# Context quantisation in phase A: bf16 rounding steps, first-batch rounding subtract moved from the pool engine to the vector engine, and an earlier split of the first shared weight chunk

A Trainium2 kernel in raw Bass, reviewed for correctness before it was run.

## The reference

~~~python
import numpy as np
import jax
import jax.numpy as jnp
def _softmax(x, axis=-1):
    return jax.nn.softmax(x, axis=axis)
def _gelu(x):
    return jax.nn.gelu(x, approximate=True)
def _silu(x):
    return jax.nn.silu(x)
def _sigmoid(x):
    return jax.nn.sigmoid(x)
def _layernorm(x, axis=-1, eps=1e-05):
    m = jnp.mean(x, axis=axis, keepdims=True)
    v = jnp.var(x, axis=axis, keepdims=True)
    return (x - m) / jnp.sqrt(v + eps)
def _scatter_add(tgt, idx, src, axis=0):
    return tgt.at[idx].add(src)
def _segment_sum(src, seg, n):
    return jax.ops.segment_sum(src, seg, n)
kernel_name = 'mk_xattn_ffn_d1_seqx_r2_4ff449'
def setup_inputs(seed: int=0):
    np.random.seed(seed)
    _w = jnp.asarray
    def _rec_inputs():
        import jax
        import jax.numpy as jnp
        _rk = jax.random.key(seed)
        x = -7.109e-05 + 0.9999 * jax.random.normal(jax.random.fold_in(_rk, 1), (4, 1024, 1024), jnp.float32)
        _lenS = 1024 - jax.random.randint(jax.random.fold_in(_rk, 7), (4,), 0, max(1, 1024 // 4) + 1, jnp.int32)
        _lenS2 = 1024 - jax.random.randint(jax.random.fold_in(_rk, 8), (4,), 0, max(1, 1024 // 4) + 1, jnp.int32)
        _ctx_2048P = jax.random.normal(jax.random.fold_in(_rk, 11), (4, 16, 1024), jnp.float32)
        _ctx_2048c = jax.random.dirichlet(jax.random.fold_in(_rk, 511), 0.3 * jnp.ones((16,), jnp.float32), (4, 1024))
        _ctx_2048t = jnp.einsum('bsk,bkd->bsd', _ctx_2048c, _ctx_2048P)
        _ctx_2048t = _ctx_2048t * jax.lax.rsqrt(jnp.mean(jnp.square(_ctx_2048t)) + 1e-12) * 0.953939
        ctx_2048 = -3.05549e-07 + 0.0199987 * (_ctx_2048t + 0.3 * jax.random.normal(jax.random.fold_in(_rk, 611), (4, 1024, 1024), jnp.float32))
        return (x, ctx_2048)
    x, ctx_2048 = _rec_inputs()
    def _L0_xattn_setup():
        import jax, jax.numpy as jnp
        import numpy as np
        FP8_MAX = 448.0
        ACT_EPS = 0.0001
        W_EPS = 1e-06
        BLK = 128
        def quant_dequant_act_1x128(x):
            E, M, K = x.shape
            xb = x.reshape(E, M, K // BLK, BLK)
            amax = jnp.max(jnp.abs(xb), axis=-1, keepdims=True)
            safe = jnp.maximum(amax, ACT_EPS)
            q = (xb * (FP8_MAX / safe)).astype(jnp.float8_e4m3fn)
            return (q.astype(jnp.float32) * (safe / FP8_MAX)).reshape(E, M, K)
        def quant_dequant_weight_128x128(w):
            E, N, K = w.shape
            wb = w.reshape(E, N // BLK, BLK, K // BLK, BLK)
            amax = jnp.max(jnp.abs(wb), axis=(2, 4), keepdims=True)
            safe = jnp.maximum(amax, W_EPS)
            q = (wb * (FP8_MAX / safe)).astype(jnp.float8_e4m3fn)
            return (q.astype(jnp.float32) * (safe / FP8_MAX)).reshape(E, N, K)
        key = jax.random.key(seed)
        kx, kw = jax.random.split(key)
        E, M, K, N = (8, 2048, 1024, 1024)
        x = jax.random.normal(kx, (E, M, K), dtype=jnp.float32)
        weight = jax.random.normal(kw, (E, N, K), dtype=jnp.float32) * 0.02
        return {'x': x, 'weight': weight}
    _L0_xattn_all = _L0_xattn_setup()
    _L0_xattn_in = {k: v for k, v in _L0_xattn_all.items() if k in ()}
    del _L0_xattn_all
    def _L0_ffn_setup():
        import jax, jax.numpy as jnp
        import numpy as np
        B, S, H = (2, 1024, 1024)
        E, G, TKG, K = (32, 8, 4, 8)
        I, SI = (512, 1024)
        ROUTED_SCALE = 2.5
        def _moe_forward(hidden_states, router_w, router_bias, w_gate, w_up, w_down, sw_gate, sw_up, sw_down):
            x = hidden_states.reshape(-1, H)
            T = x.shape[0]
            logits = x.astype(jnp.float32) @ router_w.astype(jnp.float32)
            scores = jax.nn.sigmoid(logits)
            scores_grouped = (scores + router_bias).reshape(T, G, E // G)
            top2, _ = jax.lax.top_k(scores_grouped, 2)
            group_scores = top2.sum(-1)
            _, top_groups = jax.lax.top_k(group_scores, TKG)
            mask = jnp.ones((T, G), bool).at[jnp.arange(T)[:, None], top_groups].set(False)
            masked = jnp.where(mask[:, :, None], 0.0, scores_grouped).reshape(T, E)
            _, top_k_index = jax.lax.top_k(masked, K)
            tkw = jnp.take_along_axis(scores, top_k_index, axis=-1)
            tkw = tkw / tkw.sum(-1, keepdims=True)
            tkw = (tkw * ROUTED_SCALE).astype(hidden_states.dtype)
            flat_idx = top_k_index.reshape(-1)
            sort_idx = jnp.argsort(flat_idx)
            xs = jnp.repeat(x, K, axis=0)[sort_idx]
            group_sizes = jnp.bincount(flat_idx, length=E).astype(jnp.int32)
            gate = jax.lax.ragged_dot(xs, w_gate, group_sizes)
            up = jax.lax.ragged_dot(xs, w_up, group_sizes)
            down = jax.lax.ragged_dot(jax.nn.silu(gate) * up, w_down, group_sizes)
            unsort = jnp.argsort(sort_idx)
            routed = (down[unsort].reshape(T, K, H) * tkw[..., None]).sum(axis=1)
            shared = jax.nn.silu(x @ sw_gate) * (x @ sw_up) @ sw_down
            return (routed + shared).reshape(hidden_states.shape)
        key = jax.random.key(seed)
        ks = jax.random.split(key, 9)
        def w(k, shape, fan_in):
            return jax.random.normal(k, shape, jnp.float32) / np.float32(np.sqrt(fan_in))
        return dict(hidden_states=jax.random.normal(ks[0], (B, S, H), jnp.float32), router_w=w(ks[1], (H, E), H), router_bias=jnp.zeros((E,), jnp.float32), w_gate=w(ks[2], (E, H, I), H), w_up=w(ks[3], (E, H, I), H), w_down=w(ks[4], (E, I, H), I), sw_gate=w(ks[5], (H, SI), H), sw_up=w(ks[6], (H, SI), H), sw_down=w(ks[7], (SI, H), SI))
    _L0_ffn_all = _L0_ffn_setup()
    _L0_ffn_in = {k: v for k, v in _L0_ffn_all.items() if k in ('router_w', 'router_bias', 'w_gate', 'w_up', 'w_down', 'sw_gate', 'sw_up', 'sw_down')}
    del _L0_ffn_all
    return {'x': x, 'ctx_2048': ctx_2048, 'L0_ffn_router_w': _L0_ffn_in['router_w'], 'L0_ffn_router_bias': _L0_ffn_in['router_bias'], 'L0_ffn_w_gate': _L0_ffn_in['w_gate'], 'L0_ffn_w_up': _L0_ffn_in['w_up'], 'L0_ffn_w_down': _L0_ffn_in['w_down'], 'L0_ffn_sw_gate': _L0_ffn_in['sw_gate'], 'L0_ffn_sw_up': _L0_ffn_in['sw_up'], 'L0_ffn_sw_down': _L0_ffn_in['sw_down']}
def reference(x, ctx_2048, L0_ffn_router_w, L0_ffn_router_bias, L0_ffn_w_gate, L0_ffn_w_up, L0_ffn_w_down, L0_ffn_sw_gate, L0_ffn_sw_up, L0_ffn_sw_down):
    import jax
    import jax.numpy as jnp
    def _L0_xattn_ref(x, weight):
        import jax, jax.numpy as jnp
        import numpy as np
        FP8_MAX = 448.0
        ACT_EPS = 0.0001
        W_EPS = 1e-06
        BLK = 128
        def quant_dequant_act_1x128(x):
            E, M, K = x.shape
            xb = x.reshape(E, M, K // BLK, BLK)
            amax = jnp.max(jnp.abs(xb), axis=-1, keepdims=True)
            safe = jnp.maximum(amax, ACT_EPS)
            q = (xb * (FP8_MAX / safe)).astype(jnp.float8_e4m3fn)
            return (q.astype(jnp.float32) * (safe / FP8_MAX)).reshape(E, M, K)
        def quant_dequant_weight_128x128(w):
            E, N, K = w.shape
            wb = w.reshape(E, N // BLK, BLK, K // BLK, BLK)
            amax = jnp.max(jnp.abs(wb), axis=(2, 4), keepdims=True)
            safe = jnp.maximum(amax, W_EPS)
            q = (wb * (FP8_MAX / safe)).astype(jnp.float8_e4m3fn)
            return (q.astype(jnp.float32) * (safe / FP8_MAX)).reshape(E, N, K)
        xq = quant_dequant_act_1x128(x)
        wq = quant_dequant_weight_128x128(weight)
        return jnp.einsum('emk,enk->emn', xq, wq)
    def _L0_ffn_ref(hidden_states, router_w, router_bias, w_gate, w_up, w_down, sw_gate, sw_up, sw_down):
        import jax, jax.numpy as jnp
        import numpy as np
        B, S, H = (2, 1024, 1024)
        E, G, TKG, K = (32, 8, 4, 8)
        I, SI = (512, 1024)
        ROUTED_SCALE = 2.5
        def _moe_forward(hidden_states, router_w, router_bias, w_gate, w_up, w_down, sw_gate, sw_up, sw_down):
            x = hidden_states.reshape(-1, H)
            T = x.shape[0]
            logits = x.astype(jnp.float32) @ router_w.astype(jnp.float32)
            scores = jax.nn.sigmoid(logits)
            scores_grouped = (scores + router_bias).reshape(T, G, E // G)
            top2, _ = jax.lax.top_k(scores_grouped, 2)
            group_scores = top2.sum(-1)
            _, top_groups = jax.lax.top_k(group_scores, TKG)
            mask = jnp.ones((T, G), bool).at[jnp.arange(T)[:, None], top_groups].set(False)
            masked = jnp.where(mask[:, :, None], 0.0, scores_grouped).reshape(T, E)
            _, top_k_index = jax.lax.top_k(masked, K)
            tkw = jnp.take_along_axis(scores, top_k_index, axis=-1)
            tkw = tkw / tkw.sum(-1, keepdims=True)
            tkw = (tkw * ROUTED_SCALE).astype(hidden_states.dtype)
            flat_idx = top_k_index.reshape(-1)
            sort_idx = jnp.argsort(flat_idx)
            xs = jnp.repeat(x, K, axis=0)[sort_idx]
            group_sizes = jnp.bincount(flat_idx, length=E).astype(jnp.int32)
            gate = jax.lax.ragged_dot(xs, w_gate, group_sizes)
            up = jax.lax.ragged_dot(xs, w_up, group_sizes)
            down = jax.lax.ragged_dot(jax.nn.silu(gate) * up, w_down, group_sizes)
            unsort = jnp.argsort(sort_idx)
            routed = (down[unsort].reshape(T, K, H) * tkw[..., None]).sum(axis=1)
            shared = jax.nn.silu(x @ sw_gate) * (x @ sw_up) @ sw_down
            return (routed + shared).reshape(hidden_states.shape)
        return _moe_forward(hidden_states, router_w, router_bias, w_gate, w_up, w_down, sw_gate, sw_up, sw_down)
    x = x + _L0_xattn_ref(_layernorm(x, axis=-1), ctx_2048)
    x = x + _L0_ffn_ref(_layernorm(x, axis=-1), L0_ffn_router_w, L0_ffn_router_bias, L0_ffn_w_gate, L0_ffn_w_up, L0_ffn_w_down, L0_ffn_sw_gate, L0_ffn_sw_up, L0_ffn_sw_down)
    return x
_drawn_inputs = setup_inputs
def setup_inputs(seed=0):
    import zlib
    import numpy as np
    out = dict(_drawn_inputs(seed))
    spreads = {'L0_ffn_router_bias': (0.0, 0.1)}
    factors = {}
    for name, (base, spread) in spreads.items():
        noise = np.random.default_rng([zlib.crc32(name.encode()), seed]).standard_normal(out[name].shape)
        drawn = base * np.exp(spread * noise) if base else spread * noise
        out[name] = jnp.asarray(drawn.astype(out[name].dtype))
    for name, factor in factors.items():
        out[name] = (out[name] * factor).astype(out[name].dtype)
    return out
~~~

## The kernel before

This version passed the check below.

Parts that the change does not touch are left out, as marked.

~~~python
import concourse.bass as bass
from concourse import mybir
from contextlib import ExitStack
F32 = mybir.dt.float32
F32R = mybir.dt.float32r
BF16 = mybir.dt.bfloat16
I32 = mybir.dt.int32
U32 = mybir.dt.uint32
ALU = mybir.AluOpType
ACT = mybir.ActivationFunctionType
AX_X = mybir.AxisListType.X
RMAX = bass.bass_isa.ReduceOp.max
P = 128
B, S, H = 4, 1024, 1024
T = B * S
TT = T // P
BT = S // P
KB = H // P
E, G, TOPG, TOPK = 32, 8, 4, 8
EG = E // G
I = 512
IB = I // P
SH = 2
LN_EPS, ACT_EPS, W_EPS, FP8_MAX = 1e-5, 1e-4, 1e-6, 448.0
ROUTED_SCALE = 2.5
SHT = SH * TT
RT = (T * TOPK + (P - 1) * E) // P + 1
NT = SHT + RT
LT = NT + 3
NE = SH + E
CH = KB * I
PARTS = 4
CP = CH // PARTS
MT = 3 * P
MAGIC = 1.5 * 2.0 ** 23
LOG2E, LN2_HI, LN2_LO = 1.4426950408889634, 0.693145751953125, 1.42860677e-06
EXP_C = [1.0, 1 / 2, 1 / 6, 1 / 24, 1 / 120, 1 / 720, 1 / 5040]
TAKEN = -3.0e38
ROUTE_STEPS = 20
COUNT_TILE = 14
COUNT_PAIR = COUNT_TILE // 2
assert NT % 2 == 0 and NT <= MT - 1 and IB * H == CH
def xattn_moe_program(nc, x, ctx_in, router_w, router_b, w_gate, w_up, w_down, sw_gate, sw_up, sw_down, out):
    x_rows = x.rearrange("b s h -> (b s) h")
    ctx_rows = ctx_in.rearrange("b s h -> (b s) h")
    tokens = nc.dram_tensor("tokens", [T + P, H], F32, kind="Internal").ap()
    slots = nc.dram_tensor("slots", [P * LT, 2], I32, kind="Internal").ap()
    tile_sets = nc.dram_tensor("tile_sets", [2, MT], I32, kind="Internal").ap()
    with ExitStack() as stack:
        def sb(name, shape, dt=F32):
            return stack.enter_context(nc.sbuf_tensor(name, shape, dt))
        def sem(name):
            return stack.enter_context(nc.semaphore(name))
# ... lines 54 to 98 left out
        bank = [stack.enter_context(nc.psum_tensor(f"bank{n}", [P, 512], F32)) for n in range(8)]
# ... lines 100 to 168 left out
        s_y = sem("s_y")
        block = stack.enter_context(nc.Block())
        v3 = lambda ap, a, b: ap.rearrange("p (a b) -> p a b", a=a, b=b)
        ctxT_hi = w_hi.rearrange("p c n -> p (c n)")[:, CH:CH + KB * S].rearrange("p (k n) -> p k n", k=KB)
        ctxT_lo = w_lo.rearrange("p c n -> p (c n)")[:, CH:CH + KB * S].rearrange("p (k n) -> p k n", k=KB)
        wide = lambda n: scr[:, n, :]
        NP = TT * TOPK
        slot_f = scr[:, 4, 0:NP].rearrange("p (i k) -> p i k", k=TOPK)
        slot_rows = scr[:, 4, NP:2 * NP].bitcast(I32)
        picks = scr[:, 4, 2 * NP:4 * NP].bitcast(I32).rearrange("p (n two) -> p n two", two=2)
        slot_i = scr[:, 0, 0:2 * NP].bitcast(I32).rearrange("p (a n) -> p a n", a=2)
        raw_rows = w_raw.rearrange("p c n -> p (c n)").rearrange("p (r n) -> p r n", n=H)
        cin = raw_rows[:, 0:4, :].rearrange("p r n -> p (r n)")
        xin = raw_rows[:, 4:8, :].rearrange("p r n -> p (r n)")
        quot = [raw_rows[:, 8 + n, :] for n in range(2)]
        step = raw_rows[:, 10, :]
        cstep = raw_rows[:, 11, :]
        cq = sel_e
        qT = scr[:, 3:7, :].rearrange("p r n -> p (r n)").bitcast(BF16)
        def ring(buf, t):
            at = ((t.q * 2 + t.off % 4) % 4) * H
            return buf[:, bass.ds(at, H)]
        class At:
            def __init__(self, b, q, off):
                self.bv, self.bo = b
                self.q, self.off = q, off
                self.n = off % 2
            def lag(self, n):
                return At((self.bv, self.bo), self.q, self.off - n)
            def next_batch(self):
                return At((self.bv, self.bo + 1), self.q, self.off)
            def real(self):
                return not isinstance(self.bv, int) or 0 <= self.bo * BT + self.off < TT
            def count(self, per=1, more=0):
                return self.bv * (BT * per) + self.q * (2 * per) + ((self.bo * BT + self.off) * per + more)
            def half(self, per, more=0):
                return self.bv * (BT // 2 * per) + self.q * per + ((self.bo * (BT // 2) + self.off // 2) * per + more)
            def batch(self, per, more=0):
                return self.bv * per + ((self.bo + self.off // BT) * per + more)
            def within(self, per):
                return self.q * (2 * per) + (self.off % BT) * per
        def after(eng, s, n):
            if not isinstance(n, int) or n > 0:
                eng.wait_ge(s, n)
        def phase_a(eng, step_of):
            def batch(b):
                for j in range(4):
                    step_of(At(b, 0, j))
                with eng.Fori(0, 2) as q:
                    step_of(At(b, q, 4))
                    step_of(At(b, q, 5))
            batch((0, -1))
            batch((0, 0))
            with eng.Fori(0, B - 2) as b:
                batch((b, 1))
            batch((0, B - 1))
            for j in range(4):
                step_of(At((0, B), 0, j))
        @block.sync
        def _(sp):
            sp.dma_start(rw[:], router_w.rearrange("(k p) e -> p k e", p=P)).then_inc(s_rw, 16)
            sp.dma_start(bias[:], router_b.partition_broadcast(P)).then_inc(s_rw, 16)
            def loads(t):
                c = t.next_batch()
                if c.real():
                    after(sp, s_cround, c.count(1, -3))
                    sp.sem_inc(s_passed)
                    after(sp, s_cin[c.n], c.half(16))
                    sp.sem_inc(s_passed)
                    sp.dma_start(ring(cin, c), ctx_rows[bass.ds(c.count(P), P), :]).then_inc(s_cin[c.n], 16)
                if t.real():
                    after(sp, s_x1, t.count(1, -3))
                    sp.sem_inc(s_passed)
                    after(sp, s_xin[t.n], t.half(16))
                    sp.sem_inc(s_passed)
                    sp.dma_start(ring(xin, t), x_rows[bass.ds(t.count(P), P), :]).then_inc(s_xin[t.n], 16)
            phase_a(sp, loads)
            def chunk(c, s):
                return w_raw[:, c, :].rearrange("p (k n) -> p k n", n=s)
            for s in range(SH):
                for c, src in enumerate((sw_gate, sw_up, sw_down)):
                    if s == 0:
                        sp.wait_ge(*((s_cround, TT), (s_x1, TT), (s_qT, 2 * TT))[c])
                    else:
                        sp.wait_ge(s_wlo, PARTS * (3 * (s - 1) + c + 1))
                    if c < 2:
                        sp.dma_start(chunk(c, I), src[:, s * I:(s + 1) * I].rearrange("(k p) n -> p k n", p=P)).then_inc(s_raw[c], 16)
                    else:
                        sp.dma_start(chunk(c, H), src[s * I:(s + 1) * I, :].rearrange("(k p) n -> p k n", p=P)).then_inc(s_raw[c], 16)
            with sp.Fori(0, E) as e:
                for c, src in enumerate((w_gate, w_up, w_down)):
                    sp.wait_ge(s_wlo, e * (3 * PARTS) + PARTS * (3 * (SH - 1) + c + 1))
                    rows = src.rearrange("e k n -> (e k) n")[bass.ds(e * src.shape[1], src.shape[1]), :]
                    sp.dma_start(chunk(c, src.shape[2]), rows.rearrange("(k p) n -> p k n", p=P)).then_inc(s_raw[c], 16)
        @block.gpsimd
        def _(pool):
# ... lines 265 to 286 left out
            pool.affine_select(out=tri[:], in_=tri[:], compare_op=ALU.is_gt, fill=0.0,
                               base=0, pattern=[[1, P]], channel_multiplier=-1).then_inc(s_const, 1)
            pool.dma_start(slots.rearrange("(p t) two -> p (t two)", p=P), scr[:, 1, 0:2 * LT].bitcast(I32)).then_inc(s_init, 16)
            pool.dma_start(tokens[T:T + P, :], wide(0)).then_inc(s_init, 16)
            pool.dma_start(out[T:T + P, :], wide(0)).then_inc(s_init, 16)
            pool.wait_ge(s_init, 48)
            def pool_step(t):
                c = t.next_batch()
                if c.real():
                    pool.wait_ge(s_amax, c.count(1, 1))
                    after(pool, s_cinv, c.count(1, -1))
                    pool.sem_inc(s_passed)
                    pool.partition_all_reduce(amax_all[c.n][:], amax_c[:], P, RMAX).then_inc(s_amax_all, 1)
                c = c.lag(1)
                if c.real():
                    row = ring(cin, c)
                    pool.wait_ge(s_cstep, c.count(1, 1))
                    pool.sem_inc(s_passed)
                    pool.tensor_tensor(row, row, cstep, ALU.add).then_inc(s_csum, 1)
                    pool.wait_ge(s_csum, c.count(1, 1))
                    after(pool, s_cT, c.count(1))
                    pool.sem_inc(s_passed)
                    pool.tensor_tensor(cq[:], row, cstep, ALU.subtract).then_inc(s_cround, 1)
                z = t.lag(3)
                if z.real():
                    pool.wait_ge(s_norm, z.count(1, 1))
                    pool.sem_inc(s_passed)
                    pool.dma_start(tokens[bass.ds(z.count(P), P), :], wide(1)).then_inc(s_norm_st, 16)
                if t.real():
                    pool.wait_ge(s_scaled, t.count(1, 1))
                    pool.tensor_tensor(quot[t.n], quot[t.n], step, ALU.add).then_inc(s_zq, 1)
                    pool.wait_ge(s_zq, t.count(1, 1))
                    pool.tensor_tensor(quot[t.n], quot[t.n], step, ALU.subtract).then_inc(s_round, 1)
                z = t.lag(2)
                if z.real():
                    pool.wait_ge(s_x1, z.count(1, 1))
                    pool.sem_inc(s_passed)
                    pool.dma_start(out[bass.ds(z.count(P), P), :], row_out_t[z.n]).then_inc(s_x1_st[z.n], 16)
            phase_a(pool, pool_step)
            slot_tiles = slots.rearrange("(p t) two -> p t two", p=P)
            def load_idx(dst, t, done):
                pool.dma_start(dst[:], slot_tiles[:, bass.ds(t, 1), :].rearrange("p t two -> p (t two)")).then_inc(done, 16)
            def gather(n):
                pool.indirect_dma_start(out=row_in_t[n], out_offset=None, in_=tokens[:, :],
                                        in_offset=bass.IndirectOffsetOnAxis(ap=idx_g[n][:, 0:1].bitcast(U32), axis=0)).then_inc(s_gath[n], 16)
            def tile_step(it, n):
                pool.wait_ge(s_idx_g[n], it * 16 + 32)
                pool.wait_ge(s_xT, it * 4 + (2 * n + 2))
                pool.sem_inc(s_passed)
                gather(n)
                pool.wait_ge(s_gath[1 - n], it * 16 + (16 + 16 * n))
# ... lines 338 to 348 left out
                pool.indirect_dma_start(out=out[:, :], out_offset=bass.IndirectOffsetOnAxis(ap=idx_s[n][:, 0:1].bitcast(U32), axis=0),
                                        in_=row_out_t[n], in_offset=None, compute_op=ALU.add).then_inc(s_add[n], 16)
                pool.wait_ge(s_add[n], it * 16 + 16)
                pool.sem_inc(s_passed)
# ... lines 353 to 375 left out
            with pool.Fori(0, TT // 2) as i:
                for h in range(2):
                    after(pool, s_slot_st, i * (32 * TOPK) + h * (16 * TOPK))
                    pool.tensor_copy(stage_rows[:], slot_rows[:, bass.ds(i * (2 * TOPK) + h * TOPK, TOPK)]).then_inc(s_stage, 1)
                    pool.tensor_copy(stage_picks[:], picks.rearrange("p n two -> p (n two)")[:, bass.ds(i * (4 * TOPK) + h * (2 * TOPK), 2 * TOPK)]).then_inc(s_stage, 1)
                    pool.wait_ge(s_stage, i * 4 + (2 * h + 2))
                    pool.sem_inc(s_passed)
                    for k in range(TOPK):
                        pool.indirect_dma_start(out=slots[:, :], out_offset=bass.IndirectOffsetOnAxis(ap=stage_rows[:, k:k + 1].bitcast(U32), axis=0),
                                                in_=stage_picks[:, 2 * k:2 * k + 2], in_offset=None).then_inc(s_slot_st, 16)
                    tile_step(i + first, h)
            with pool.Fori(first + TT // 2, SHT // 2 - 2) as it:
                for n in range(2):
                    tile_step(it, n)
            pool.wait_ge(s_slot_st, 16 * TOPK * TT)
            pairs = pool.value_load(pairs_i[0:1, 0:1], min_val=SHT // 2 + 1, max_val=NT // 2)
            with pool.Fori(SHT // 2 - 2, NT // 2) as it:
                with pool.If(it < pairs):
                    for n in range(2):
                        tile_step(it, n)
            for s, more in ((s_add[0], 0), (s_add[1], 0), (s_idx_g[0], 32), (s_idx_g[1], 16), (s_idx_s[0], 16), (s_idx_s[1], 16), (s_gath[0], 16), (s_gath[1], 16)):
                pool.wait_ge(s, pairs * 16 + more)
                pool.sem_inc(s_passed)
        @block.scalar
        def _(act):
            def root(k, t):
                act.wait_ge(s_var[k], t.count(1, 1))
                act.activation(sd[k][:], sm[k][:, 0:1], ACT.Sqrt).then_inc(s_sqrt[k], 1)
            def context_hi(t, h):
                after(act, s_prod, t.batch(2 * BT, h - 1))
                after(act, s_cqT, t.batch(BT, BT // 2 * (h + 1)))
                for k in range(KB):
                    for i in range(4 * h, 4 * h + 4):
                        ins = act.activation(ctxT_hi[:, k, i * P:(i + 1) * P], qT[:, (i * KB + k) * P:(i * KB + k + 1) * P],
                                             ACT.Copy, scale=cscale[:, i * KB + k:i * KB + k + 1])
                    ins.then_inc(s_chi, 1)
            def context_quotient(c):
                if c.real():
                    act.wait_ge(s_cinv, c.count(1, 1))
                    for k in range(KB):
                        part = ring(cin, c)[:, k * P:(k + 1) * P]
                        ins = act.activation(part, part, ACT.Copy, scale=cinv[:, 1, k:k + 1])
                    ins.then_inc(s_cquot, 1)
            def act_step(t):
                c = t.next_batch()
                if t.real():
                    root(0, t)
                z = t.lag(3)
                if z.real():
                    act.wait_ge(s_root, z.count(1, 1))
                    after(act, s_norm_st, z.count(16))
                    after(act, s_nT, z.count(2))
                    act.activation(wide(1), row_out_t[z.n], ACT.Identity, bias=sm[1][:, 5:6], scale=sm[1][:, 4:5]).then_inc(s_norm, 1)
                if c.off != 0:
                    context_quotient(c)
                z = t.lag(1)
                if z.real():
                    after(act, s_prod, z.count(2))
                    for h in range(2):
                        act.wait_ge(s_qT, z.count(2, h + 1))
                        act.activation(xT_hi[:, 4 * h:4 * h + 4, :], v3(bank[h][:], 4, P), ACT.Copy).then_inc(s_qhi, 1)
                z = t.lag(4)
                if z.real():
                    act.wait_ge(s_logit, z.count(1, 1))
                    act.activation(wide(0)[:, bass.ds(z.count(E), E)], bank[4][:, 0:E], ACT.Copy).then_inc(s_logit_s, 1)
                z = t.lag(3)
                if z.real():
                    after(act, s_logit, z.count(1))
                    for h in range(2):
                        act.wait_ge(s_nT, z.count(2, h + 1))
                        act.activation(wide(2)[:, h * 512:(h + 1) * 512], bank[2 + h][:], ACT.Copy).then_inc(s_nTs, 1)
                z = c.lag(2)
                if z.real():
                    act.wait_ge(s_cT, z.count(1, 1))
                    after(act, s_clo, z.batch(2 * KB))
                    act.activation(qT[:, bass.ds(z.within(H), H)], bank[5][:].bitcast(BF16), ACT.Copy).then_inc(s_cqT, 1)
                if t.real() and t.off == 1:
                    context_hi(t, 1)
                z = t.lag(2)
                if z.real():
                    root(1, z)
                if t.real():
                    act.wait_ge(s_round, t.count(1, 1))
                    for k in range(KB):
                        ins = act.activation(quot[t.n][:, k * P:(k + 1) * P], quot[t.n][:, k * P:(k + 1) * P], ACT.Copy, scale=qscale[t.n][:, 2, k:k + 1])
                    ins.then_inc(s_back, 1)
                if t.real() and t.off == 0:
                    context_hi(t, 0)
                if c.off == 0:
                    context_quotient(c)
            phase_a(act, act_step)
            def split_hi(c, loaded):
                act.wait_ge(s_raw[c], loaded)
                for s in range(PARTS):
                    part = slice(s * CP, (s + 1) * CP)
                    act.activation(w_hi[:, c, part], w_raw[:, c, part], ACT.Copy).then_inc(s_whi, 1)
            def gathered_hi(k):
                for c in range(2):
                    act.wait_ge(s_xT, k * 2 + (c + 1))
                    act.activation(xT_hi[:, 4 * c:4 * c + 4, :], v3(bank[c][:], 4, P), ACT.Copy).then_inc(s_xhi, 1)
            split_hi(0, 16)
            act.wait_ge(s_prod, 2 * TT)
            for c in (1, 2):
                split_hi(c, 16)
            gathered_hi(0)
            def tile(it, n):
                t = it * 2 + n
                last = act.value_load(tile_row[0:1, 1, bass.ds(t, 1)], min_val=0, max_val=1)
                set_no = act.value_load(tile_row[0:1, 0, bass.ds(t, 1)], min_val=0, max_val=NE - 1)
                act.wait_ge(s_gate, t + 1)
                act.wait_ge(s_h, t * 2)
                act.activation(silu[:], bank[2][:], ACT.Silu).then_inc(s_silu, 1)
                with act.If(last > 0):
                    split_hi(0, set_no * 16 + 32)
                for u in range(2):
                    act.wait_ge(s_hT, t * 2 + (u + 1))
                    act.activation(hT_hi[:, 2 * u:2 * u + 2, :], v3(bank[5][:, 0:256], 2, P), ACT.Copy).then_inc(s_hhi, 1)
                act.wait_ge(s_up, t * 2 + 2)
                gathered_hi(t + 1)
                with act.If(last > 0):
                    split_hi(1, set_no * 16 + 32)
                    act.wait_ge(s_down, t * 2 + 2)
                    split_hi(2, set_no * 16 + 32)
                for c in range(2):
                    act.wait_ge(s_down, t * 2 + (c + 1))
# ... lines 501 to 518 left out
        def _(v):
            chain = [None, 0, 0]
            def start(s, before):
                chain[:] = [s, before, 0]
            def link(ins):
                chain[2] += 1
                ins.then_inc(chain[0], 1)
                v.wait_ge(chain[0], chain[1] + chain[2])
            def moments(src, k):
                v.bn_stats(stats[k][:, 0, :], src[:, 0:512])
                link(v.bn_stats(stats[k][:, 1, :], src[:, 512:1024]))
                v.sem_inc(s_passed)
                link(v.bn_aggr(mv[k][:], stats[k].rearrange("p a b -> p (a b)")))
                v.tensor_scalar(sm[k][:, 0:1], mv[k][:, 1:2], LN_EPS, None, ALU.add).then_inc(s_var[k], 1)
            def inverse_root(k):
                m = sm[k]
                link(v.reciprocal(m[:, 1:2], sd[k][:]))
                link(v.scalar_tensor_tensor(m[:, 2:3], m[:, 1:2], m[:, 0:1], m[:, 1:2], ALU.mult, ALU.mult))
                link(v.tensor_scalar(m[:, 3:4], m[:, 2:3], -0.5, 1.5, ALU.mult, ALU.add))
                link(v.tensor_tensor(m[:, 4:5], m[:, 3:4], m[:, 1:2], ALU.mult))
            def rounding_step(dst, src):
                link(v.tensor_scalar(dst.bitcast(U32), src.bitcast(U32), 0x7F800000, None, ALU.bitwise_and))
                return v.tensor_scalar(dst, dst, 2.0 ** -6, 1.5 * 2.0 ** 20, ALU.max, ALU.mult)
            K_CS, K_C, K_Q, K_P, K_R = 1, 2, 13, 2, 4
            def context_lo(t, h):
                for k in range(KB):
                    v.wait_ge(s_chi, t.batch(2 * KB, KB * h + k + 1))
                    for i in range(4 * h, 4 * h + 4):
                        ins = v.scalar_tensor_tensor(ctxT_lo[:, k, i * P:(i + 1) * P], qT[:, (i * KB + k) * P:(i * KB + k + 1) * P],
                                                     cscale[:, i * KB + k:i * KB + k + 1], ctxT_hi[:, k, i * P:(i + 1) * P].bitcast(F32),
                                                     ALU.mult, ALU.subtract)
                    ins.then_inc(s_clo, 1)
            def context_scales(c):
                if c.real():
                    start(s_dve_ctx, c.count(K_C))
                    v.wait_ge(s_amax_all, c.count(1, 1))
                    link(v.tensor_scalar(cinv[:, 0, :], amax_all[c.n][:], W_EPS, None, ALU.max))
                    link(v.reciprocal(cinv[:, 1, :], cinv[:, 0, :]))
                    v.tensor_scalar(cscale[:, bass.ds(c.within(KB), KB)], cinv[:, 0, :], 1.0 / FP8_MAX, None, ALU.mult)
                    v.tensor_scalar(cinv[:, 1, :], cinv[:, 1, :], FP8_MAX, None, ALU.mult).then_inc(s_cinv, 1)
                    assert chain[2] == K_C, chain
            def dve_step(t):
                c = t.next_batch()
                if c.real():
                    v.wait_ge(s_cin[c.n], c.half(16, 16))
                    after(v, s_amax_all, c.count(1))
                    v.tensor_reduce(amax_c[:], v3(ring(cin, c), KB, P), AX_X, ALU.max, apply_absolute_value=True).then_inc(s_amax, 1)
                z = c.lag(1)
                if z.real():
                    start(s_dve_cs, z.count(K_CS))
                    v.wait_ge(s_cquot, z.count(1, 1))
                    after(v, s_cround, z.count(1))
                    rounding_step(cstep, ring(cin, z)).then_inc(s_cstep, 1)
                    assert chain[2] == K_CS, chain
                if t.real():
                    start(s_dve_q, t.count(K_Q))
                    v.wait_ge(s_xin[t.n], t.half(16, 16))
                    moments(ring(xin, t), 0)
                    mine = list(chain)
                if c.off != 0:
                    context_scales(c)
                z = t.lag(3)
                if z.real():
                    start(s_dve_r, z.count(K_R))
                    v.wait_ge(s_sqrt[1], z.count(1, 1))
                    after(v, s_norm, z.count(1))
                    inverse_root(1)
                    v.scalar_tensor_tensor(sm[1][:, 5:6], mv[1][:, 0:1], -1.0, sm[1][:, 4:5], ALU.mult, ALU.mult).then_inc(s_root, 1)
                    assert chain[2] == K_R, chain
                if t.real():
# ... lines 589 to 591 left out
                    inverse_root(0)
                    after(v, s_qT, t.count(2, -2))
                    link(v.tensor_scalar(q, ring(xin, t), mv[0][:, 0:1], sm[0][:, 4:5], ALU.subtract, ALU.mult))
                    link(v.tensor_reduce(amax[:], v3(q, KB, P), AX_X, ALU.max, apply_absolute_value=True))
                    link(v.tensor_scalar(qs[:, 0, :], amax[:], ACT_EPS, None, ALU.max))
                    link(v.reciprocal(qs[:, 1, :], qs[:, 0, :]))
                    v.tensor_scalar(qs[:, 1, :], qs[:, 1, :], FP8_MAX, None, ALU.mult)
                    link(v.tensor_scalar(qs[:, 2, :], qs[:, 0, :], 1.0 / FP8_MAX, None, ALU.mult))
                    link(v.tensor_tensor(v3(q, KB, P), v3(q, KB, P), qs[:, 1, :].unsqueeze(2).to_broadcast([P, KB, P]), ALU.mult))
                    after(v, s_round, t.count(1))
                    rounding_step(step, q).then_inc(s_scaled, 1)
                    assert chain[2] == K_Q, chain
                z = t.lag(2)
                if z.real():
                    after(v, s_x1_st[z.n], z.half(16))
                    after(v, s_norm, z.count(1, -1))
                    for h in range(2):
                        cols = slice(h * 512, (h + 1) * 512)
                        v.wait_ge(s_prod, z.count(2, h + 1))
                        ins = v.tensor_tensor(row_out_t[z.n][:, cols], bank[6 + h][:], ring(xin, z)[:, cols], ALU.add)
                    ins.then_inc(s_x1, 1)
                y = t.lag(1)
                if y.real():
                    for h in range(2):
                        v.wait_ge(s_qhi, y.count(2, h + 1))
                        v.tensor_tensor(xT_lo[:, 4 * h:4 * h + 4, :], v3(bank[h][:], 4, P),
                                        xT_hi[:, 4 * h:4 * h + 4, :].bitcast(F32), ALU.subtract).then_inc(s_qlo, 1)
                if t.real() and t.off == 1:
                    context_lo(t, 1)
                if z.real():
                    start(s_dve_p, z.count(K_P))
                    v.wait_ge(s_x1, z.count(1, 1))
                    after(v, s_root, z.count(1))
                    moments(row_out_t[z.n], 1)
                    assert chain[2] == K_P, chain
                if t.real() and t.off == 0:
                    context_lo(t, 0)
                if c.off == 0:
                    context_scales(c)
            v.wait_ge(s_const, 18)
            phase_a(v, dve_step)
            def split_lo(c, parts, before):
                for s in parts:
                    part = slice(s * CP, (s + 1) * CP)
                    v.wait_ge(s_whi, before + (c * PARTS + s + 1))
                    v.tensor_tensor(w_lo[:, c, part], w_raw[:, c, part], w_hi[:, c, part].bitcast(F32), ALU.subtract).then_inc(s_wlo, 1)
            def gathered_lo(k):
                for c in range(2):
                    v.wait_ge(s_xhi, k * 2 + (c + 1))
                    v.tensor_tensor(xT_lo[:, 4 * c:4 * c + 4, :], v3(bank[c][:], 4, P),
                                    xT_hi[:, 4 * c:4 * c + 4, :].bitcast(F32), ALU.subtract).then_inc(s_xlo, 1)
            def tile(it, n):
                t = it * 2 + n
                early = isinstance(t, int)
                if not early:
                    last = v.value_load(tile_row[0:1, 1, bass.ds(t, 1)], min_val=0, max_val=1)
                    set_no = v.value_load(tile_row[0:1, 0, bass.ds(t, 1)], min_val=0, max_val=NE - 1)
                    with v.If(last > 0):
                        split_lo(0, range(0, PARTS // 2), set_no * (3 * PARTS) + 3 * PARTS)
                v.wait_ge(s_silu, t + 1)
                for u in range(2):
                    cols = slice(256 * u, 256 * u + 256)
                    v.wait_ge(s_up, t * 2 + (u + 1))
                    v.tensor_tensor(hid[:, cols], bank[3 + u][:, 0:256], silu[:, cols], ALU.mult).then_inc(s_h, 1)
                    v.wait_ge(s_hhi, t * 2 + (u + 1))
                    v.tensor_tensor(hT_lo[:, 2 * u:2 * u + 2, :], v3(bank[5][:, 0:256], 2, P),
                                    hT_hi[:, 2 * u:2 * u + 2, :].bitcast(F32), ALU.subtract).then_inc(s_hlo, 1)
                gathered_lo(t + 1)
                if not early:
                    with v.If(last > 0):
                        split_lo(0, range(PARTS // 2, PARTS), set_no * (3 * PARTS) + 3 * PARTS)
                        for c in (1, 2):
                            split_lo(c, range(PARTS), set_no * (3 * PARTS) + 3 * PARTS)
# ... lines 665 to 763 left out
            def numbered(ks):
                place = eti(0).rearrange("p e i -> p i e")
                picks_w = picks.bitcast(F32).rearrange("p (i k) two -> p i k two", k=TOPK)
                for k in ks:
                    link(v.scalar_tensor_tensor(tte(3), tte(2), float(k + 1), place, ALU.is_equal, ALU.mult))
# ... lines 769 to 771 left out
            def tables():
                tok = token_no[:].unsqueeze(2).to_broadcast([P, TT, TOPK])
                v.tensor_copy(picks.rearrange("p (i k) two -> p i k two", k=TOPK)[:, :, :, 0], tok)
                link(v.tensor_copy(slot_i[:, 0, :], slot_f.rearrange("p i k -> p (i k)")))
                link(v.tensor_scalar(slot_i[:, 1, :], slot_i[:, 0, :], 7, None, ALU.logical_shift_right))
                link(v.tensor_scalar(slot_i[:, 0, :], slot_i[:, 0, :], P - 1, None, ALU.bitwise_and))
                v.scalar_tensor_tensor(slot_rows[:], slot_i[:, 0, :], float(LT), slot_i[:, 1, :], ALU.mult, ALU.add).then_inc(s_slots, 1)
                v.tensor_copy(tile_f[:, 0, :], tile_no[:])
                link(v.tensor_scalar(tile_f[:, 1, :], tile_no[:], 1.0, None, ALU.add))
                cmp = lambda d: wide(2 + d)[:, 0:3 * E].rearrange("p (c e) -> p c e", e=E)
                ends = ef[:, 7, :].unsqueeze(1).to_broadcast([P, 3, E])
                for d in range(2):
                    link(v.tensor_tensor(cmp(d), tile_f[:, d, :].unsqueeze(2).to_broadcast([P, 3, E]), ends, ALU.is_ge))
                    link(v.tensor_reduce(tile_c[:, d, :], cmp(d), AX_X, ALU.add))
                    link(v.scalar_tensor_tensor(tile_c[:, d, :], tile_f[:, d, :], float(TT), tile_c[:, d, :], ALU.is_ge, ALU.add))
                    link(v.scalar_tensor_tensor(tile_c[:, d, :], tile_f[:, d, :], float(SHT), tile_c[:, d, :], ALU.is_ge, ALU.add))
                    link(v.tensor_scalar(tile_c[:, d, :], tile_c[:, d, :], float(NE - 1), None, ALU.min))
                v.tensor_copy(set_i[:, 0, :], tile_c[:, 0, :])
                v.tensor_tensor(set_i[:, 1, :], tile_c[:, 1, :], tile_c[:, 0, :], ALU.subtract).then_inc(s_sets, 1)
            split_lo(0, range(PARTS), 0)
            gathered_lo(0)
            scores_1()
            for c in (1, 2):
                split_lo(c, range(PARTS), 0)
            groups = TT // 8
            tile(0, 0)
            scores_2()
            tile(0, 1)
            scores_3()
            tile(0, 2)
            groups_1()
            tile(0, 3)
            groups_2()
            tile(0, 4)
            groups_3()
# ... lines 807 to 832 left out
        def _(pe):
            def transposes(dst, src, c, done):
                for k in range(4):
                    last = pe.transpose(dst[:, k * P:(k + 1) * P], src[:, (4 * c + k) * P:(4 * c + k + 1) * P], ident[:])
                last.then_inc(done, 1)
            def products(dst, xs, ws, first, last):
                pe.matmul(dst, xs[0], ws[0], start=first, stop=False)
                pe.matmul(dst, xs[0], ws[1], start=False, stop=False)
# ... lines 841 to 843 left out
            def pe_step(t):
# ... lines 845 to 866 left out
                for h in range(2):
# ... lines 868 to 875 left out
                    if h == 0 and c.real():
                        pe.wait_ge(s_cround, c.count(1, 1))
                        after(pe, s_cqT, c.count(1))
                        for k in range(KB):
                            last = pe.transpose(bank[5][:].bitcast(BF16)[:, k * P:(k + 1) * P], cq[:, k * P:(k + 1) * P], ident_b[:])
                        last.then_inc(s_cT, 1)
            phase_a(pe, pe_step)
            def count_picks():
# ... lines 884 to 896 left out
            def tile(it, n):
                t = it * 2 + n
                set_no = pe.value_load(tile_row[0:1, 0, bass.ds(t, 1)], min_val=0, max_val=NE - 1)
                pe.wait_ge(s_xlo, t * 2 + 2)
                pe.wait_ge(s_wlo, set_no * (3 * PARTS) + 1 * PARTS)
                hi, lo = w_of(0, I)
                for k in range(KB):
                    last = products(bank[2][:], (xT_hi[:, k, :], xT_lo[:, k, :]), (hi[:, k, :], lo[:, k, :]), k == 0, k == KB - 1)
                last.then_inc(s_gate, 1)
                pe.wait_ge(s_wlo, set_no * (3 * PARTS) + 2 * PARTS)
                hi, lo = w_of(1, I)
                def hidden(u):
# ... lines 909 to 922 left out
                hidden(1)
                pe.wait_ge(s_wlo, set_no * (3 * PARTS) + 3 * PARTS)
                pe.wait_ge(s_y, t * 2)
                hi, lo = w_of(2, H)
# ... lines 927 to 950 left out
_INS = ['x', 'ctx_2048', 'L0_ffn_router_w', 'L0_ffn_router_bias', 'L0_ffn_w_gate', 'L0_ffn_w_up', 'L0_ffn_w_down',
        'L0_ffn_sw_gate', 'L0_ffn_sw_up', 'L0_ffn_sw_down']
def kernel(**inputs):
# ... lines 954 to 959 left out
    for name in _INS:
        a = _np.ascontiguousarray(inputs[name])
        arrays[f"in_{name}_dram"] = a
        args.append(nc.dram_tensor(f"in_{name}_dram", a.shape, _mybir.dt.from_np(a.dtype), kind="ExternalInput").ap())
    args.append(nc.dram_tensor("out_0_dram", (T + P, H), F32, kind="ExternalOutput").ap())
# ... lines 965 to 968 left out
~~~

## The change

The change lightens the attention phase. The rounding steps `step` and `cstep` become bf16, built from the upper 16 bits of each fp32 quotient, which is exact because each step is a power of two times 1.5. During the first context batch, when the vector engine has no token tiles to process, it takes over the subtract that writes `cq`, so that the pool engine does only the add. The hi/lo split of the first shared weight chunk is spread over the four tail steps of phase A instead of following it.

~~~diff
--- before.py
+++ after.py
@@ -5,8 +5,9 @@
 F32R = mybir.dt.float32r
 BF16 = mybir.dt.bfloat16
 I32 = mybir.dt.int32
 U32 = mybir.dt.uint32
+U16 = mybir.dt.uint16
 ALU = mybir.AluOpType
 ACT = mybir.ActivationFunctionType
 AX_X = mybir.AxisListType.X
 RMAX = bass.bass_isa.ReduceOp.max
@@ -180,10 +181,10 @@
         raw_rows = w_raw.rearrange("p c n -> p (c n)").rearrange("p (r n) -> p r n", n=H)
         cin = raw_rows[:, 0:4, :].rearrange("p r n -> p (r n)")
         xin = raw_rows[:, 4:8, :].rearrange("p r n -> p (r n)")
         quot = [raw_rows[:, 8 + n, :] for n in range(2)]
-        step = raw_rows[:, 10, :]
-        cstep = raw_rows[:, 11, :]
+        step = raw_rows[:, 10, 0:H // 2].bitcast(BF16)
+        cstep = raw_rows[:, 11, 0:H // 2].bitcast(BF16)
         cq = sel_e
         qT = scr[:, 3:7, :].rearrange("p r n -> p (r n)").bitcast(BF16)
         def ring(buf, t):
             at = ((t.q * 2 + t.off % 4) % 4) * H
@@ -209,8 +210,10 @@
                 return self.q * (2 * per) + (self.off % BT) * per
         def after(eng, s, n):
             if not isinstance(n, int) or n > 0:
                 eng.wait_ge(s, n)
+        def first_batch(c):
+            return isinstance(c.bv, int) and c.bo * BT + c.off < BT
         def phase_a(eng, step_of):
             def batch(b):
                 for j in range(4):
                     step_of(At(b, 0, j))
@@ -302,12 +305,13 @@
                     row = ring(cin, c)
                     pool.wait_ge(s_cstep, c.count(1, 1))
                     pool.sem_inc(s_passed)
                     pool.tensor_tensor(row, row, cstep, ALU.add).then_inc(s_csum, 1)
-                    pool.wait_ge(s_csum, c.count(1, 1))
-                    after(pool, s_cT, c.count(1))
-                    pool.sem_inc(s_passed)
-                    pool.tensor_tensor(cq[:], row, cstep, ALU.subtract).then_inc(s_cround, 1)
+                    if not first_batch(c):
+                        pool.wait_ge(s_csum, c.count(1, 1))
+                        after(pool, s_cT, c.count(1))
+                        pool.sem_inc(s_passed)
+                        pool.tensor_tensor(cq[:], row, cstep, ALU.subtract).then_inc(s_cround, 1)
                 z = t.lag(3)
                 if z.real():
                     pool.wait_ge(s_norm, z.count(1, 1))
                     pool.sem_inc(s_passed)
@@ -400,8 +404,13 @@
         def _(act):
             def root(k, t):
                 act.wait_ge(s_var[k], t.count(1, 1))
                 act.activation(sd[k][:], sm[k][:, 0:1], ACT.Sqrt).then_inc(s_sqrt[k], 1)
+            def split_hi(c, loaded, parts=range(PARTS)):
+                act.wait_ge(s_raw[c], loaded)
+                for s in parts:
+                    part = slice(s * CP, (s + 1) * CP)
+                    act.activation(w_hi[:, c, part], w_raw[:, c, part], ACT.Copy).then_inc(s_whi, 1)
             def context_hi(t, h):
                 after(act, s_prod, t.batch(2 * BT, h - 1))
                 after(act, s_cqT, t.batch(BT, BT // 2 * (h + 1)))
                 for k in range(KB):
@@ -462,19 +471,15 @@
                 if t.real() and t.off == 0:
                     context_hi(t, 0)
                 if c.off == 0:
                     context_quotient(c)
+                if isinstance(t.bv, int) and t.bo == B:
+                    split_hi(0, 16, [t.off])
             phase_a(act, act_step)
-            def split_hi(c, loaded):
-                act.wait_ge(s_raw[c], loaded)
-                for s in range(PARTS):
-                    part = slice(s * CP, (s + 1) * CP)
-                    act.activation(w_hi[:, c, part], w_raw[:, c, part], ACT.Copy).then_inc(s_whi, 1)
             def gathered_hi(k):
                 for c in range(2):
                     act.wait_ge(s_xT, k * 2 + (c + 1))
                     act.activation(xT_hi[:, 4 * c:4 * c + 4, :], v3(bank[c][:], 4, P), ACT.Copy).then_inc(s_xhi, 1)
-            split_hi(0, 16)
             act.wait_ge(s_prod, 2 * TT)
             for c in (1, 2):
                 split_hi(c, 16)
             gathered_hi(0)
@@ -536,11 +541,17 @@
                 link(v.scalar_tensor_tensor(m[:, 2:3], m[:, 1:2], m[:, 0:1], m[:, 1:2], ALU.mult, ALU.mult))
                 link(v.tensor_scalar(m[:, 3:4], m[:, 2:3], -0.5, 1.5, ALU.mult, ALU.add))
                 link(v.tensor_tensor(m[:, 4:5], m[:, 3:4], m[:, 1:2], ALU.mult))
             def rounding_step(dst, src):
-                link(v.tensor_scalar(dst.bitcast(U32), src.bitcast(U32), 0x7F800000, None, ALU.bitwise_and))
+                upper = src.bitcast(U16).rearrange("p (n two) -> p n two", two=2)[:, :, 1]
+                link(v.tensor_scalar(dst.bitcast(U16), upper, 0x7F80, None, ALU.bitwise_and))
                 return v.tensor_scalar(dst, dst, 2.0 ** -6, 1.5 * 2.0 ** 20, ALU.max, ALU.mult)
             K_CS, K_C, K_Q, K_P, K_R = 1, 2, 13, 2, 4
+            def split_lo(c, parts, before):
+                for s in parts:
+                    part = slice(s * CP, (s + 1) * CP)
+                    v.wait_ge(s_whi, before + (c * PARTS + s + 1))
+                    v.tensor_tensor(w_lo[:, c, part], w_raw[:, c, part], w_hi[:, c, part].bitcast(F32), ALU.subtract).then_inc(s_wlo, 1)
             def context_lo(t, h):
                 for k in range(KB):
                     v.wait_ge(s_chi, t.batch(2 * KB, KB * h + k + 1))
                     for i in range(4 * h, 4 * h + 4):
@@ -556,21 +567,30 @@
                     link(v.reciprocal(cinv[:, 1, :], cinv[:, 0, :]))
                     v.tensor_scalar(cscale[:, bass.ds(c.within(KB), KB)], cinv[:, 0, :], 1.0 / FP8_MAX, None, ALU.mult)
                     v.tensor_scalar(cinv[:, 1, :], cinv[:, 1, :], FP8_MAX, None, ALU.mult).then_inc(s_cinv, 1)
                     assert chain[2] == K_C, chain
+            def context_rounded(z):
+                v.wait_ge(s_csum, z.count(1, 1))
+                after(v, s_cT, z.count(1))
+                v.tensor_tensor(cq[:], ring(cin, z), cstep, ALU.subtract).then_inc(s_cround, 1)
             def dve_step(t):
                 c = t.next_batch()
                 if c.real():
                     v.wait_ge(s_cin[c.n], c.half(16, 16))
                     after(v, s_amax_all, c.count(1))
                     v.tensor_reduce(amax_c[:], v3(ring(cin, c), KB, P), AX_X, ALU.max, apply_absolute_value=True).then_inc(s_amax, 1)
+                z = c.lag(2)
+                if z.real() and first_batch(z):
+                    context_rounded(z)
                 z = c.lag(1)
                 if z.real():
                     start(s_dve_cs, z.count(K_CS))
                     v.wait_ge(s_cquot, z.count(1, 1))
                     after(v, s_cround, z.count(1))
                     rounding_step(cstep, ring(cin, z)).then_inc(s_cstep, 1)
                     assert chain[2] == K_CS, chain
+                    if first_batch(z) and z.off == -1:
+                        context_rounded(z)
                 if t.real():
                     start(s_dve_q, t.count(K_Q))
                     v.wait_ge(s_xin[t.n], t.half(16, 16))
                     moments(ring(xin, t), 0)
@@ -627,15 +647,12 @@
                 if t.real() and t.off == 0:
                     context_lo(t, 0)
                 if c.off == 0:
                     context_scales(c)
+                if isinstance(t.bv, int) and t.bo == B:
+                    split_lo(0, [t.off], 0)
             v.wait_ge(s_const, 18)
             phase_a(v, dve_step)
-            def split_lo(c, parts, before):
-                for s in parts:
-                    part = slice(s * CP, (s + 1) * CP)
-                    v.wait_ge(s_whi, before + (c * PARTS + s + 1))
-                    v.tensor_tensor(w_lo[:, c, part], w_raw[:, c, part], w_hi[:, c, part].bitcast(F32), ALU.subtract).then_inc(s_wlo, 1)
             def gathered_lo(k):
                 for c in range(2):
                     v.wait_ge(s_xhi, k * 2 + (c + 1))
                     v.tensor_tensor(xT_lo[:, 4 * c:4 * c + 4, :], v3(bank[c][:], 4, P),
@@ -787,9 +804,8 @@
                     link(v.scalar_tensor_tensor(tile_c[:, d, :], tile_f[:, d, :], float(SHT), tile_c[:, d, :], ALU.is_ge, ALU.add))
                     link(v.tensor_scalar(tile_c[:, d, :], tile_c[:, d, :], float(NE - 1), None, ALU.min))
                 v.tensor_copy(set_i[:, 0, :], tile_c[:, 0, :])
                 v.tensor_tensor(set_i[:, 1, :], tile_c[:, 1, :], tile_c[:, 0, :], ALU.subtract).then_inc(s_sets, 1)
-            split_lo(0, range(PARTS), 0)
             gathered_lo(0)
             scores_1()
             for c in (1, 2):
                 split_lo(c, range(PARTS), 0)
~~~

## The check

The check is the build for the chip, then a run in the instruction-level simulator with its race detector on. The run must end, and the outputs must be finite and agree with the reference within bounds. The ways it can end:

A. it passes
B. a data race: two accesses to the same memory (SBUF, PSUM or DRAM) that nothing orders, a PSUM bank conflict among them
C. a semaphore race: a wait that different increments can meet, or an increment or clear that is not ordered with a wait and can change what the wait sees
D. deadlock or hang: instructions wait on each other for ever, whether the build finds the cycle, the simulator stops, or the run times out
E. NaN or inf turns up in an output or on the way
F. wrong values: finite, but they differ from the reference by more than the check allows
G. a read of memory that was never written or still holds another tile's data, or an access out of bounds
H. the build refuses the kernel: no space, an operand or instruction that the hardware rules do not allow, or a check of the builder such as low-precision accumulation
I. the chip stops the program with an error

## The review, before the run

**bf16 steps.** `upper` takes the odd u16 of each fp32, and 0x7F80 keeps the exponent. The Trainium skill (DVE: scalar operands, raw-bit mode, write accounting and state across instructions) says u16 streams are zero-extended and their low 16 bits written back, so the mask is exact. Multiplying by `1.5 * 2.0 ** 20` gives two significant bits, which bf16 holds. Each view is 1024 elements, so shapes agree. `src.bitcast(U16)` on a ring slice with a run-time offset is a small build risk.

**Tail split.** `split_hi(0, 16, [t.off])` and `split_lo(0, [t.off], 0)` run for `t.bo == B`, j = 0..3. That gives four increments each of `s_whi` and `s_wlo`, as before. `ctxT_hi` and `ctxT_lo` start at `CH`, so chunk 0 lies outside them. The scalar engine's split waits for a load whose own wait is `s_cround` at 32, and the vector split comes after what the scalar engine needs in the same step. No cycle found.

**`cstep` and `cin` in steady state, first batch.**
- The vector engine's subtract waits for `s_csum` at z+1. The pool engine raises that only after `s_cstep`, so both `cstep` and the row are ready.
- The next `rounding_step(cstep, …)` waits for `s_cround`, so it cannot overwrite a step still in use.
- The reload of a ring slot waits for `c.count(1, -3)`, which is the increment of that row's subtract.
- `cq` is reused after `s_cT` at z, which means the previous tile has been transposed.

**Batch boundary, least trusted.** `s_cround` should rise once per context tile: 0..7 from the vector engine, 8..31 from the pool engine. The vector engine's calls to `context_rounded`, trip by trip, are:
- Batch (0,-1): j=2 gives tile 0 and j=3 gives tile 1. The q loop gives 2, 3, 4, 5.
- Batch (0,0), j=0: c has bo=1, off=0. `c.lag(2)` has off=-2, which is tile 6. `c.lag(1)` has off=-1, so `if first_batch(z) and z.off == -1` runs tile 7.
- Batch (0,0), j=1: c has off=1, so `c.lag(2)` has off=-1. `z.real()` holds, and `first_batch` computes 1*8-1 = 7 < 8. Tile 7 runs again.
- j=2: 8 < 8 is false, and the calls stop.

The vector engine therefore issues nine subtracts and nine increments for eight tiles. The pool engine correctly skips 0..7 and adds 24 more, for a total of 33.

The second tile-7 subtract is not protected:
- Its wait on `s_cT` is for 7, which covers tile 6 only. The tensor engine may read `cq` for tile 7 as soon as `s_cround` reaches 8, and the second write to `cq` is not ordered after that read. Between the two calls the vector engine waits on `s_chi` for h=0. That chain reaches `s_cT` at 7, not 8.
- It reads ring slot 7 % 4 = 3. The load of tile 11 into slot 3 is allowed once `s_cround` is 8, which the first call already gave.

Afterwards the counter runs one ahead:
- The tensor engine's wait for 9 (tile 8) is met by the repeat. Its transposes can read `cq` before or during the pool engine's write for tile 8.
- `rounding_step` for tile 9 may overwrite `cstep` while the pool engine still uses tile 8's step.
- The weight load's wait for `TT` is met by tile 30's increment, one early.

**Nature of the failure.** Extra increments on a `wait_ge` counter cannot block, so a hang is unlikely. Wrong context columns would follow, but the race detector should meet the unordered accesses first. The surplus increment might seem to make `s_cround` ambiguous. However, it precedes the pool engine's tile-8 increment, because that needs `s_cstep` at 9, raised by a later vector instruction. A memory conflict on `cq` or the `cin` ring is thus the likelier first report.

Chances: A 3%, B 82%, C 7%, D 2%, E 0.5%, F 3%, G 0.5%, H 1.5%, I 0.5%.

Forecast: B

## The result

The version failed with a data race.

~~~text
RaceCondition: Single-core race (core 0)
READ(w_raw) without proper synchronization with prior op WRITE(w_raw) that updates s_cin1 to 96, but this READ only waited on s_cin1 >= 80. The prior op is SDMA packets on HWDGE queue of SP (qSPDynamicHW) engines 0,1,2,3,4,5,6,7,8,9,10,11,12,13,14,15 (#16 on engine 0).
Prior Instruction I-150 :  SP DMACopy out=[dt.float32@w_raw_set+3072:[[12288, 128], [1, 1024]]] in=[dt.float32@in_ctx_2048_dram_set+1441792:[[1024, 128], [1, 1024]]] queue=qSPDynamicHW mode=Copy oob_is_err=True cce_op=AluOpType.bypass single_packet=False ant_dge_precooked=True  update:S[s_cin1]+=16
Current Instruction I-3998 : DVE TensorTensor wait:S[s_cT]>=7 out=[dt.bfloat16@sel_e_set:[[1024, 128], [1, 1024]]] in=[dt.float32@w_raw_set+3072:[[12288, 128], [1, 1024]], dt.bfloat16@w_raw_set+22528:[[24576, 128], [1, 1024]]] op=AluOpType.subtract  update:S[s_cround]++1
~~~

## The repair

A later version passed the same check. Against the failing version:

~~~diff
--- before.py
+++ after.py
@@ -573,19 +573,19 @@
                 after(v, s_cT, z.count(1))
                 v.tensor_tensor(cq[:], ring(cin, z), cstep, ALU.subtract).then_inc(s_cround, 1)
             def dve_step(t):
                 c = t.next_batch()
                 if c.real():
                     v.wait_ge(s_cin[c.n], c.half(16, 16))
                     after(v, s_amax_all, c.count(1))
                     v.tensor_reduce(amax_c[:], v3(ring(cin, c), KB, P), AX_X, ALU.max, apply_absolute_value=True).then_inc(s_amax, 1)
                 z = c.lag(2)
-                if z.real() and first_batch(z):
+                if z.real() and first_batch(z) and z.off != -1:
                     context_rounded(z)
                 z = c.lag(1)
                 if z.real():
                     start(s_dve_cs, z.count(K_CS))
                     v.wait_ge(s_cquot, z.count(1, 1))
                     after(v, s_cround, z.count(1))
                     rounding_step(cstep, ring(cin, z)).then_inc(s_cstep, 1)
                     assert chain[2] == K_CS, chain
                     if first_batch(z) and z.off == -1:
~~~

## Why

**The fault.** Tile 7 of the first context batch is subtracted twice on the vector engine. Two call sites in `dve_step` both select it:

- `if z.real() and first_batch(z):` with `z = c.lag(2)`
- `if first_batch(z) and z.off == -1:` with `z = c.lag(1)`

**Counting the trips.** `first_batch` is true when `c.bo * BT + c.off < BT` and `bv` is a Python integer. Batch (0,-1) has `c.bo` = 0, and its `lag(2)` calls give tiles 0 to 5. In batch (0,0), `c.bo` is 1:

- j=0: `lag(2)` has off -2, which is tile 6. `lag(1)` has off -1, so the special line runs tile 7.
- j=1: `lag(2)` has off -1, and 8 - 1 = 7 is below 8, so tile 7 runs again.
- j=2: 8 is not below 8, so the calls stop.

That makes nine calls and nine increments of `s_cround` for eight tiles.

**How the message comes about.** The reported read is at `w_raw_set+3072`. Offset -1 gives `off % 4` = 3, and 3 * 1024 = 3072, so this is ring slot 3. The second input, at `w_raw_set+22528` in bf16, is row 11, which is `cstep`. The wait `S[s_cT]>=7` is the one `context_rounded` emits for tile 7.

The prior write loads from `in_ctx_2048_dram_set+1441792`. Divided by 1024 this is row 1408, which is tile 11. Tile 11 is the sixth odd tile, so its load takes `s_cin1` to 96. It also belongs in slot 3.

Its release is `after(sp, s_cround, c.count(1, -3))`, which for tile 11 is `s_cround` >= 8. The first, proper subtract of tile 7 supplies the eighth increment. From then on nothing makes the sync engine's load into slot 3 wait for the repeat.

The value 80 shows which of the two calls was caught. At j=0 the vector engine's last wait on `s_cin1` was for tile 7, value 64. At j=1 `v.wait_ge(s_cin[c.n], c.half(16, 16))` is for tile 9, which is 4 * 16 + 16 = 80. The racing instruction is therefore the repeat at j=1. It reads slot 3 after the slot was handed to tile 11, with no wait for that load.

**The repair.** The only changed line is `if z.real() and first_batch(z) and z.off != -1:`. Offset -1 with `bo` = 0 is not real, so the new condition drops exactly one call: the repeat at j=1. The vector engine then makes eight subtracts, the pool engine makes 24, and `s_cround` ends at 32. The stray read, the stray write of `cq` and the surplus increment all disappear. This is a cure; no wait was added to quiet the checker.

The bf16 steps, the 16-bit exponent mask, the `if not first_batch(c):` guard in the pool engine and the earlier weight split are all unchanged in the version that passed. They have no part in the failure.

**Not settled.** The run stopped at the first conflict. Whether the unordered write of `cq`, or the counter running one ahead, would also have been reported was not run. Dropping the `lag(1)` call and keeping the `lag(2)` one was not run either.

## On a chip

By the code it could do harm on a chip, depending on timing (not run): the repeat can write values derived from tile 11's raw row into `cq`, and the ninth increment lets the tensor engine's wait for tile 8 pass before the pool engine has written that tile. No hardware rule shown would order the repeat's read and the load either way: the Trainium skill (DMA: Bandwidth & Descriptors) says DMA data counts as landed only at the full semaphore count, and this read waited for 80, not 96, while the load's wait, `s_cround` >= 8, is already met without the repeat.

## The review in hindsight

The review forecast B and named the fault before the run. The deciding step was counting the calls at the batch boundary: "`first_batch` computes 1*8-1 = 7 < 8. Tile 7 runs again."

It also predicted the pair that the tool reported: "The load of tile 11 into slot 3 is allowed once `s_cround` is 8, which the first call already gave." It listed the `cq` conflict first and the ring second, and left open which would be reported. The report was the ring.

Its reason for choosing B over C also agrees with the code and the report, though one report does not test it. It argued that the surplus increment comes before the pool engine's tile-8 increment, because that one needs a later vector instruction, so a memory conflict was the likelier first report.

Its suspicion about `src.bitcast(U16)` on a run-time offset did not come true, since that line stands in the version that passed.

## What to carry to other kernels

When work is moved between engines for only part of a loop, list every call by tile number across the boundary trips and check that each tile is handled exactly once. A special case that handles a tile one step early needs a matching exclusion at its ordinary place. Add up the increments of the shared counter over all engines: one too many cannot block a `wait_ge`, but it can release buffers early. When a race report gives addresses and semaphore values, turn them back into tile numbers; here the 80 told the repeat from the proper call.
